# A change to a kernel

A Trainium2 kernel in Tile for eight cores. Each change is traced through the code before it is run; then its result is given, and at the end why.

## The reference

~~~python
import numpy as np
import jax
import jax.numpy as jnp
def _softmax(x, axis=-1):
    return jax.nn.softmax(x, axis=axis)
def _gelu(x):
    return jax.nn.gelu(x, approximate=True)
def _silu(x):
    return jax.nn.silu(x)
def _sigmoid(x):
    return jax.nn.sigmoid(x)
def _layernorm(x, axis=-1, eps=1e-05):
    m = jnp.mean(x, axis=axis, keepdims=True)
    v = jnp.var(x, axis=axis, keepdims=True)
    return (x - m) / jnp.sqrt(v + eps)
def _scatter_add(tgt, idx, src, axis=0):
    return tgt.at[idx].add(src)
def _segment_sum(src, seg, n):
    return jax.ops.segment_sum(src, seg, n)
kernel_name = 'mk_recurrent_d1_jaxref_r8_e9e358'
def setup_float32(seed: int=0):
    np.random.seed(seed)
    _w = jnp.asarray
    def _L0_attn_setup():
        import jax, jax.numpy as jnp
        import numpy as np
        D_MODEL = 128
        NUM_HEADS = 16
        HEAD_DIM = D_MODEL // NUM_HEADS
        WINDOW = 128
        SCALE = HEAD_DIM ** (-0.5)
        key = jax.random.key(0)
        ks = jax.random.split(key, 5)
        B, S = (2, 256)
        x = jax.random.normal(ks[0], (B, S, D_MODEL), dtype=jnp.float32)
        init = lambda k: jax.random.normal(k, (D_MODEL, D_MODEL), dtype=jnp.float32) * D_MODEL ** (-0.5)
        return {'x': x, 'Wq': init(ks[1]), 'Wk': init(ks[2]), 'Wv': init(ks[3]), 'Wo': init(ks[4])}
    _L0_attn_in = _L0_attn_setup()
    def _L0_ffn_setup():
        import jax, jax.numpy as jnp
        import numpy as np
        E, D, F = (8, 128, 512)
        B, S = (4, 256)
        def _layernorm(x, g, b, eps=1e-05):
            mu = jnp.mean(x, axis=-1, keepdims=True)
            var = jnp.var(x, axis=-1, keepdims=True)
            return (x - mu) * jax.lax.rsqrt(var + eps) * g + b
        key = jax.random.key(0)
        ks = jax.random.split(key, 5)
        return {'input_features': jax.random.normal(ks[0], (B, S, D), jnp.float32), 'centroids': jax.random.normal(ks[1], (E, D), jnp.float32) * 0.1, 'ln_g': jnp.ones((E, D), jnp.float32), 'ln_b': jnp.zeros((E, D), jnp.float32), 'w1': jax.random.normal(ks[2], (E, F, D), jnp.float32) * (1.0 / np.sqrt(D).astype(np.float32)), 'b1': jnp.zeros((E, F), jnp.float32), 'w2': jax.random.normal(ks[3], (E, D, F), jnp.float32) * (1.0 / np.sqrt(F).astype(np.float32)), 'b2': jnp.zeros((E, D), jnp.float32)}
    _L0_ffn_in = _L0_ffn_setup()
    _d = {'L0_attn_x': _L0_attn_in['x'], 'L0_attn_Wq': _L0_attn_in['Wq'], 'L0_attn_Wk': _L0_attn_in['Wk'], 'L0_attn_Wv': _L0_attn_in['Wv'], 'L0_attn_Wo': _L0_attn_in['Wo'], 'L0_ffn_centroids': _L0_ffn_in['centroids'], 'L0_ffn_ln_g': _L0_ffn_in['ln_g'], 'L0_ffn_ln_b': _L0_ffn_in['ln_b'], 'L0_ffn_w1': _L0_ffn_in['w1'], 'L0_ffn_b1': _L0_ffn_in['b1'], 'L0_ffn_w2': _L0_ffn_in['w2'], 'L0_ffn_b2': _L0_ffn_in['b2']}
    _x0 = _d['L0_attn_x']
    _d['L0_attn_x'] = jax.random.normal(jax.random.fold_in(jax.random.key(0), 1), (4, 512, 128), dtype=_x0.dtype)
    del _x0
    return _d
def reference_float32(L0_attn_x, L0_attn_Wq, L0_attn_Wk, L0_attn_Wv, L0_attn_Wo, L0_ffn_centroids, L0_ffn_ln_g, L0_ffn_ln_b, L0_ffn_w1, L0_ffn_b1, L0_ffn_w2, L0_ffn_b2):
    def _L0_attn_ref(x, Wq, Wk, Wv, Wo):
        import jax, jax.numpy as jnp
        import numpy as np
        D_MODEL = 128
        NUM_HEADS = 16
        HEAD_DIM = D_MODEL // NUM_HEADS
        WINDOW = 128
        SCALE = HEAD_DIM ** (-0.5)
        B, S, _ = x.shape
        def heads(W):
            return (x @ W.T).reshape(B, S, NUM_HEADS, HEAD_DIM).transpose(0, 2, 1, 3)
        q, k, v = (heads(Wq), heads(Wk), heads(Wv))
        attn = jnp.einsum('bhqd,bhkd->bhqk', q, k) * SCALE
        idx = jnp.arange(S)
        band = jnp.abs(idx[:, None] - idx[None, :]) <= WINDOW
        attn = jnp.where(band[None, None], attn, -jnp.inf)
        attn = jax.nn.softmax(attn, axis=-1)
        out = jnp.einsum('bhqk,bhkd->bhqd', attn, v)
        out = out.transpose(0, 2, 1, 3).reshape(B, S, D_MODEL)
        return out @ Wo.T
    def _L0_ffn_ref(input_features, centroids, ln_g, ln_b, w1, b1, w2, b2):
        import jax, jax.numpy as jnp
        import numpy as np
        E, D, F = (8, 128, 512)
        B, S = (4, 256)
        def _layernorm(x, g, b, eps=1e-05):
            mu = jnp.mean(x, axis=-1, keepdims=True)
            var = jnp.var(x, axis=-1, keepdims=True)
            return (x - mu) * jax.lax.rsqrt(var + eps) * g + b
        Bf, Sf, Df = input_features.shape
        x = input_features.reshape(-1, Df)
        aff = x @ centroids.T
        assign = jnp.argmax(aff, axis=1)
        order = jnp.argsort(assign)
        xs = x[order]
        es = assign[order]
        alpha = jax.nn.sigmoid(jnp.take_along_axis(aff[order], es[:, None], axis=1))
        nE = centroids.shape[0]
        y = jnp.zeros_like(xs)
        for e in range(nE):
            h = _layernorm(xs, ln_g[e], ln_b[e])
            h = jax.nn.relu(h @ w1[e].T + b1[e])
            ye = xs + h @ w2[e].T + b2[e]
            y = y + jnp.where((es == e)[:, None], ye, 0.0)
        out_sorted = alpha * y + (1.0 - alpha) * xs
        inv = jnp.argsort(order)
        return out_sorted[inv].reshape(Bf, Sf, Df)
    x = L0_attn_x
    xn = _layernorm(x, axis=-1)
    s = _L0_attn_ref(xn, L0_attn_Wq, L0_attn_Wk, L0_attn_Wv, L0_attn_Wo)
    g = _silu(_L0_ffn_ref(xn, L0_ffn_centroids, L0_ffn_ln_g, L0_ffn_ln_b, L0_ffn_w1, L0_ffn_b1, L0_ffn_w2, L0_ffn_b2))
    x = x + s * g
    return x
_drawn_inputs = setup_float32
def setup_float32(seed=0):
    import zlib
    import numpy as np
    out = dict(_drawn_inputs(seed))
    spreads = {'L0_ffn_ln_g': (1.0, 0.6),
     'L0_ffn_ln_b': (0.0, 0.8),
     'L0_ffn_b1': (0.0, 0.8),
     'L0_ffn_b2': (0.0, 0.8)}
    factors = {}
    for name, (base, spread) in spreads.items():
        noise = np.random.default_rng([zlib.crc32(name.encode()), seed]).standard_normal(out[name].shape)
        drawn = base * np.exp(spread * noise) if base else spread * noise
        out[name] = jnp.asarray(drawn.astype(out[name].dtype))
    for name, factor in factors.items():
        out[name] = (out[name] * factor).astype(out[name].dtype)
    return out
def setup_inputs():
    return {k: jnp.asarray(v).astype(jnp.bfloat16) for k, v in setup_float32(0).items()}
def reference(**inputs):
    out = reference_float32(**{k: v.astype(jnp.float32) for k, v in inputs.items()})
    return jax.tree.map(lambda v: v.astype(jnp.bfloat16), out)
~~~

## The kernel

This version passes the check below. Lines that stand in the diff are not repeated here, as marked.

~~~python
import numpy as np
import ml_dtypes
import concourse.bass as bass
from concourse import mybir
from concourse.libnrt import PhysicalAddress, logical_to_physical_core_id
from concourse.replica_groups import get_dma_mask_from_physical
from concourse.kernels.custom_comms.mesh import tile_mesh_allgather_device
BF = mybir.dt.bfloat16
F32 = mybir.dt.float32
U32 = mybir.dt.uint32
I32 = mybir.dt.int32
ALU = mybir.AluOpType
ACTF = mybir.ActivationFunctionType
AX = mybir.AxisListType
EPS = 1e-5
SCALE = 8.0 ** -0.5
BIG = 1e30
CAP = 64
SAFE = 64.0
GROUPS = [list(range(8))]
def input_shard_spec():
    all8 = ("core_a", "core_b", "hbm")
    return {
        "L0_attn_x": (("core_a", "core_b"), None, None),
        "L0_ffn_ln_g": (all8, None),
        "L0_ffn_ln_b": (all8, None),
        "L0_ffn_w1": (all8, None, None),
        "L0_ffn_b1": (all8, None),
        "L0_ffn_w2": (all8, None, None),
    }
def kernel(tc, ins, outs):
    nc = tc.nc
    x = ins["L0_attn_x"]
    out = outs[0]
    eye = np.eye(128, dtype=np.float32)
    k_np = np.zeros((128, 476), np.float32)
    k_np[:, 0:128] = eye
    k_np[:, 128:256] = eye[::-1]
    for p in range(128):
        k_np[p, 256 + (p // 8) % 4] = 1.0
    k_np[:, 260:268] = np.arange(8)
    k_np[:, 268:332] = np.arange(1, 65)
    k_np[:, 332:460] = np.triu(np.ones((128, 128)))
    for p in range(128):
        k_np[p, 460 + p // 8] = 1.0
    c_k = nc.inline_tensor(k_np.astype(ml_dtypes.bfloat16), name="c_const")
# ... lines 47 to 62 stand in the diff
        nc.scalar.dma_start(out=cid[:], in_=c_k[:, :])
        ident = cid[:, 0:128]
        iota64 = cid[:, 268:332]
        tri = cid[:, 332:460]
        heads = cid[:, 460:476]
        w1n = sb.tile([128, 4, 128], BF, name="w1n")
        nc.sync.dma_start(out=w1n[:].rearrange("p c d -> p (c d)"), in_=ins["L0_ffn_w1"][0].rearrange("(p c) d -> p (c d)", c=4))
        wnat = sb.tile([128, 4, 128], BF, name="wnat")
        nc.scalar.dma_start(out=wnat[:, 0, :], in_=ins["L0_attn_Wq"][:, :])
        w2n = sb.tile([128, 512], BF, name="w2n")
        nc.sync.dma_start(out=w2n[:], in_=ins["L0_ffn_w2"][0])
        nc.scalar.dma_start(out=wnat[:, 1, :], in_=ins["L0_attn_Wk"][:, :])
        nc.scalar.dma_start(out=wnat[:, 2, :], in_=ins["L0_attn_Wv"][:, :])
        nc.sync.dma_start(out=wnat[:, 3, :], in_=ins["L0_attn_Wo"][:, :])
        gb = sb.tile([128, 2], BF, name="gb")
        nc.gpsimd.dma_start(out=gb[:, 0:1], in_=ins["L0_ffn_ln_g"][0].rearrange("(p o) -> p o", o=1))
        nc.gpsimd.dma_start(out=gb[:, 1:2], in_=ins["L0_ffn_ln_b"][0].rearrange("(p o) -> p o", o=1))
        b1r = sb.tile([1, 512], BF, name="b1r")
        nc.gpsimd.dma_start(out=b1r[:], in_=ins["L0_ffn_b1"][:, :])
        cent = sb.tile([8, 128], BF, name="cent")
        nc.gpsimd.dma_start(out=cent[:], in_=ins["L0_ffn_centroids"][:, :])
        b2n = sb.tile([8, 128], BF, name="b2n")
        nc.gpsimd.dma_start(out=b2n[:], in_=ins["L0_ffn_b2"][:, :])
        E = mybir.EngineType
        order = tc.manual_schedule(engines={E.PE, E.Activation, E.DVE, E.Pool})
# ... lines 88 to 98 stand in the diff
        nc.sync.dma_start(out=xe[0:64, :], in_=x[0][bass.ds(sh * 384, 128), :].rearrange("(p t) d -> p (t d)", t=2))
        nc.sync.dma_start(out=xe[64:128, :], in_=x[0][bass.ds(sh * 128 + 128, 128), :].rearrange("(p t) d -> p (t d)", t=2))
        ones = sb.tile([128, 128], BF, name="ones")
        nc.vector.memset(ones[:], 1.0)
        on128 = sb.tile([1, 128], BF, name="on128")
# ... lines 104 to 109 stand in the diff
        xs = [xa, xb_, xc]
        st = sb.tile([128, 3, 6], F32, name="st")
        mv = sb.tile([128, 3, 2], F32, name="mv")
        for b in range(3):
            nc.vector.bn_stats(st[:, b, :], xs[b])
        for b in range(3):
            nc.vector.bn_aggr(mv[:, b, :], st[:, b, :])
        vv = sb.tile([128, 5], F32, name="vv")
        nc.vector.tensor_scalar_add(vv[:, 0:3], mv[:, :, 1], EPS)
        nc.vector.tensor_scalar(out=vv[:, 3:5], in0=mv[:, 0:2, 1], scalar1=1.0 + EPS, scalar2=EPS + EPS * EPS, op0=ALU.mult, op1=ALU.add)
        rr = sb.tile([128, 5], F32, name="rr")
        nc.scalar.activation(rr[:], vv[:], ACTF.Ln)
        nc.scalar.activation(rr[:], rr[:], ACTF.Exp, scale=-0.5)
        cf = sb.tile([128, 12], F32, name="cf")
# ... lines 124 to 194 stand in the diff
        nc.vector.tensor_copy(centT[:], aps[:, 768:776])
# ... lines 196 to 203 stand in the diff
        def keep_ge(ap, sign, n):
            nc.gpsimd.affine_select(out=ap, in_=ap, pattern=[[0, n], [-sign, 128]], base=0, channel_multiplier=sign,
# ... lines 206 to 225 stand in the diff
                    h = 4 * (2 * gp + gi) + m
                    pv(P, gi, 0, 0, 0, h)
                    pv(P, gi, 384, 1, 1, h)
# ... lines 229 to 277 stand in the diff
        def vcopy(vps):
            nc.vector.tensor_copy(vaug[:, :, :, 0:8], vps[:, 0:384].rearrange("p (b h c) -> p b h c", b=3, h=16))
        mx = sb.tile([128, 2, 8], F32, name="mx")
        mi = sb.tile([128, 2, 8], U32, name="mi")
        al = sb.tile([128, 2], F32, name="al")
        mif = sb.tile([128, 2], F32, name="mif")
        oneh = sb.tile([128, 2, 8], BF, name="oneh")
        wgt = sb.tile([128, 2, 8], BF, name="wgt")
        wgT = sb.tile([8, 256], BF, name="wgT")
        ra = sb.tile([128, 2], F32, name="ra")
        u1 = sb.tile([128, 2, 128], BF, name="u1")
        posm = sb.tile([128, 2, 8], BF, name="posm")
        sel = sb.tile([128, 2, 8, 64], BF, name="sel")
# ... lines 291 to 443 stand in the diff
            mm = sb.tile([128, 2, 16], F32, name="mm")
            nm = sb.tile([128, 2, 16], BF, name="nm")
# ... lines 446 to 452 stand in the diff
                nc.tensor.matmul(S[:, 1, 0:384], lhsT=qm[r, m, 128:256], rhs=kT[r, 0:384], start=True, stop=False, **mk)
                nc.tensor.matmul(S[:, 1, 0:128], lhsT=ident, rhs=nu[:], start=False, stop=False, **mk)
# ... lines 455 to 473 stand in the diff
            uT = sb.tile([128, 256], BF, name="uT")
            ng = sb.tile([128, 256], BF, name="ng")
            nc.vector.tensor_copy(uT[:], tp2[:, 0:256])
# ... lines 477 to 483 stand in the diff
                hL = wkp.tile([128, 4, 256], BF, name="P")
                nc.vector.tensor_scalar_max(hL[:], H[:], 0.0)
                for c in range(4):
                    for t in range(2):
                        nc.tensor.matmul(yps[:, t * 128:(t + 1) * 128], lhsT=hL[:, c, t:256:2], rhs=wall2[:, e, c * 128:(c + 1) * 128],
                                         start=False, stop=False, skip_group_check=True)
            gate()
            combine()
        with cond.Else():
            combine()
        order.__exit__(None, None, None)
        with tc.collective(replica_groups=GROUPS, shared_outs=[every[:]], sems=1, stream="out") as cc_:
            recv = cc_.sems[0]
            for arm in tc.SwitchCoreId([mybir.EngineType.Pool], n=512):
                rank = arm.logical % 8
                dst = PhysicalAddress.from_phys(
                    logical_to_physical_core_id(arm.logical - rank, arm.node_id_4), node_id=arm.node_id_4)
                if rank != 0:
                    mask = get_dma_mask_from_physical(arm.pa.phys, dst.phys)
                    for b in range(2):
                        d = 64 * (b ^ (rank & 1))
                        cc_.remote_dma(every[d:d + 64, rank - 1, :], res[64 * b:64 * b + 64, :], remote_sem=recv, dma_engine_mask=mask,
                                       pid=dst.pnc, routing_id=dst.rid)
                else:
                    cc_.wait_entry_barrier(synchronizes=[every[:]])
                    n_inc = 0
                    for r in range(1, 8):
                        src = logical_to_physical_core_id(arm.logical + r, arm.node_id_4)
                        n_inc += 2 * bin(get_dma_mask_from_physical(src, arm.pa.phys)).count("1")
                    cc_.wait_inc(recv, n_inc, acquire=[every[:]])
        orow = out[:, :, :].rearrange("a s d -> (a s) d").rearrange("(k p t) d -> p k (t d)", p=128, t=2)
        nc.scalar.dma_start(out=orow[:, 0, :], in_=res[:])
        nc.sync.dma_start(out=orow[:, 1:8, :], in_=every[:])
~~~

## The check

Each version is built for the chip and then run in the instruction-level simulator with its race detector on. The run must end, and the outputs must be finite and agree with the reference within bounds. A version can fail by a data race, a semaphore race, a deadlock, NaN or inf, wrong values, a read of memory that it has not written, or a refusal by the build. The simulator fills memory that was never written with NaN and refuses most reads of bytes that still belong to an earlier tile. Tile gives a tile its slot at its first write; tiles of one tag take their slots in the order in which the code first writes them, while other ready work may be reordered; a deadlock over slots is found when the kernel is built. The race detector takes semaphore waits and drains, with what follows from them, as order. Queue order serves between TensorE's matmuls and transposes, except in the row-tile case below; on another engine it does not order a compute instruction's write after an earlier compute instruction's read, whatever the distance. It also counts as data races, when nothing orders them, two engines on one PSUM bank and 32-partition quadrant, reads included; two matmuls from different row tiles of one tiling mode into one bank and quadrant; and two Pool instructions in which different Q7 cores both read or both write the same 16 partitions, the cores being counted from each operand's start partition. A wait on an engine's compute instruction covers its earlier compute instructions. Most reads of SBUF or PSUM bytes last written under another tensor's name are refused, padding included.

## Change 1, to the kernel above

~~~diff
--- before.py
+++ after.py
@@ -47,16 +47,14 @@
     nc.scalar.preload_act_table_set("natural_log_exp_and_others")
     with (
         tc.tile_pool(name="sb", bufs=1) as sb,
-        tc.tile_pool(name="wp", bufs=4) as wkp,
-        tc.tile_pool(name="wh", bufs=4) as wkh,
-        tc.psum_pool(name="pss", bufs=2) as pss,
-        tc.psum_pool(name="psh", bufs=2) as psh,
-        tc.psum_pool(name="acc", bufs=1) as acc,
+        tc.tile_pool(name="wp", bufs=10) as wkp,
+        tc.tile_pool(name="wh", bufs=2) as wkh,
+        tc.psum_pool(name="ps", bufs=1) as ps,
     ):
-        def stile(shape, dt, name):
-            return pss.tile(shape, dt, name=name, tag="s")
-        def htile(shape, dt, name):
-            return psh.tile(shape, dt, name=name, tag="h")
+        def pair(tag, shape, dt, name):
+            return ps.tile(shape, dt, name=name, tag=tag)
+        def bank(tag, shape, dt, name):
+            return ps.tile(shape, dt, name=name, tag=tag)
         x4 = sb.tile([128, 4, 128], BF, name="x4")
         nc.sync.dma_start(out=x4[:], in_=x[0].rearrange("(k p) d -> p k d", p=128))
         cid = sb.tile([128, 476], BF, name="cid")
@@ -88,11 +86,9 @@
         order.__enter__()
         zeros = sb.tile([128, 512], BF, name="zeros")
         nc.vector.memset(zeros[:], 0.0)
-        ops = acc.tile([128, 512], F32, name="ops")
-        yacc = acc.tile([128, 4, 128], F32, name="yacc")
-        yflat = yacc[:].rearrange("p q d -> p (q d)")
+        warm = bank("y", [128, 512], F32, "warm")
         for i in range(7):
-            nc.tensor.matmul(yflat, lhsT=zeros[:, 0:128], rhs=zeros[:], start=True, stop=True, skip_group_check=True)
+            nc.tensor.matmul(warm[:], lhsT=zeros[:, 0:128], rhs=zeros[:], start=True, stop=True, skip_group_check=True)
         vh = nc.vector.partition_id() % 2
         sh = nc.sync.partition_id() % 2
         xe = sb.tile([128, 256], BF, name="xe")
@@ -104,6 +100,8 @@
         nc.vector.memset(on128[:], 1.0 / 128.0)
         vaug = sb.tile([128, 3, 16, 9], BF, name="vaug")
         nc.vector.memset(vaug[:], 1.0)
+        every = sb.tile([128, 7, 256], BF, name="every")
+        nc.vector.memset(every[:], 0.0)
         xa = x4[:, bass.ds(vh * 3, 1), :].rearrange("p o d -> p (o d)")
         xb_ = x4[:, bass.ds(vh + 1, 1), :].rearrange("p o d -> p (o d)")
         xc = x4[:, bass.ds(2 - vh, 1), :].rearrange("p o d -> p (o d)")
@@ -124,71 +122,73 @@
         nc.vector.tensor_copy(cf[:], cid[:, 256:268])
         ij = sb.tile([128, 128], BF, name="ij")
         nc.vector.tensor_copy(ij[:], cid[:, bass.ds(vh * 128, 128)])
-        wps = htile([128, 1024], BF, "wps")
+        wps = pair("a", [128, 2048], BF, "wps")
         for c in range(4):
             nc.tensor.transpose(wps[:, c * 128:(c + 1) * 128], w1n[:, c, :], ident)
         w1t = sb.tile([128, 512], BF, name="w1t")
         nc.vector.tensor_copy(w1t[:], wps[:, 0:512])
+        aps = pair("b", [128, 2048], BF, "aps")
+        for i in range(2):
+            nc.tensor.transpose(aps[:, i * 128:(i + 1) * 128], wnat[:, i, :], ident)
         w2v = w2n[:].rearrange("d (p c) -> d c p", c=4)
         for c in range(4):
-            nc.tensor.transpose(wps[:, 512 + c * 128:512 + (c + 1) * 128], w2v[:, c, :], ident)
-        aps = htile([128, 1024], BF, "aps")
-        for i in range(2):
-            nc.tensor.transpose(aps[:, i * 128:(i + 1) * 128], wnat[:, i, :], ident)
+            nc.tensor.transpose(aps[:, 1024 + c * 128:1152 + c * 128], w2v[:, c, :], ident)
         wt = sb.tile([128, 3, 128], BF, name="wt")
         nc.scalar.preload_act_table_set("exp_and_others")
         z = sb.tile([128, 3, 128], BF, name="z")
-        zps = stile([128, 2048], BF, "zps")
+        zps = pair("c", [128, 2048], BF, "zps")
         for b in range(3):
             nc.vector.tensor_scalar(out=z[:, b, :], in0=xs[b], scalar1=mv[:, b, 0:1], scalar2=rr[:, b:b + 1], op0=ALU.subtract, op1=ALU.mult)
             nc.tensor.transpose(zps[:, b * 128:(b + 1) * 128], z[:, b, :], ij[:])
         nc.vector.tensor_copy(wt[:, 0:2, :].rearrange("p a b -> p (a b)"), aps[:, 0:256])
+        zr = sb.tile([128, 384], BF, name="zr")
+        nc.vector.tensor_copy(zr[:], zps[:, 0:384])
         rat = sb.tile([128, 2], F32, name="rat")
         nc.vector.reciprocal(rat[:], rr[:, 0:2])
         nc.vector.tensor_tensor(out=rat[:], in0=rat[:], in1=rr[:, 3:5], op=ALU.mult)
-        zr = sb.tile([128, 384], BF, name="zr")
-        nc.vector.tensor_copy(zr[:], zps[:, 0:384])
         gbf = sb.tile([128, 2], F32, name="gbf")
         nc.gpsimd.tensor_copy(gbf[:], gb[:])
         gn = sb.tile([128, 1], F32, name="gn")
         nc.gpsimd.tensor_scalar(out=gn[:], in0=gbf[:, 1:2], scalar1=gbf[:, 0:1], scalar2=1.0 / 128.0, op0=ALU.subtract, op1=ALU.mult)
         fold = sb.tile([128, 128], BF, name="fold")
         nc.gpsimd.tensor_scalar(out=fold[:], in0=ident, scalar1=gbf[:, 0:1], scalar2=gn[:], op0=ALU.mult, op1=ALU.add)
-        every = sb.tile([128, 7, 256], BF, name="every")
-        nc.gpsimd.memset(every[:], 0.0)
+        cz = sb.tile([128, 128], BF, name="cz")
+        nc.gpsimd.memset(cz[:], 0.0)
+        mneg = sb.tile([128, 256], BF, name="mneg")
+        nc.gpsimd.affine_select(out=mneg[:, 128:256], in_=cz[:], pattern=[[1, 128]], base=0, channel_multiplier=-1, compare_op=ALU.is_ge, fill=-BIG)
+        nc.gpsimd.affine_select(out=mneg[:, 0:128], in_=cz[:], pattern=[[-1, 128]], base=0, channel_multiplier=1, compare_op=ALU.is_ge, fill=-BIG)
         wsend1 = sb.tile([128, 512], BF, name="wsend1")
         wsend2 = sb.tile([128, 512], BF, name="wsend2")
-        nc.vector.tensor_copy(wsend2[:], wps[:, 512:1024])
-        qk = stile([128, 1024], F32, "qk")
-        nc.tensor.matmul(ops[:, 0:256], lhsT=wt[:, 0, :], rhs=zr[:, 0:256], start=True, stop=True)
-        nc.tensor.matmul(qk[:, 0:384], lhsT=wt[:, 1, :], rhs=zr[:], start=True, stop=True)
+        wf = pair("a", [128, 1024], F32, "wf")
+        nc.tensor.matmul(wf[:, 0:512], lhsT=fold[:], rhs=w1t[:], start=True, stop=False)
+        nc.tensor.matmul(wf[:, 0:512].rearrange("d (c p) -> d c p", c=4), lhsT=on128[:], rhs=b1r[:].rearrange("o (p c) -> o c p", c=4), start=False, stop=True)
+        nc.scalar.copy(wsend1[:], wf[:, 0:512])
+        nc.scalar.copy(wsend2[:], aps[:, 1024:1536])
+        wall1 = sb.tile([128, 8, 512], BF, name="wall1")
+        wall2 = sb.tile([128, 8, 512], BF, name="wall2")
+        coll = tc.collective(replica_groups=GROUPS, shared_outs=[wall1[:], wall2[:]], sems=2)
+        cw = coll.__enter__()
+        i1 = cw.remote_dma_broadcast_einops(wall1[:], wsend1[:], remote_sem=cw.sems[0], repeat="R p f -> S p R f")
+        i2 = cw.remote_dma_broadcast_einops(wall2[:], wsend2[:], remote_sem=cw.sems[1], repeat="R p f -> S p R f")
+        cw.wait_inc(cw.sems[0], i1, acquire=[wall1[:]])
+        cw.wait_inc(cw.sems[1], i2, acquire=[wall2[:]])
+        coll.__exit__(None, None, None)
+        qps = bank("o", [128, 512], F32, "qps")
+        kps = bank("y", [128, 512], F32, "kps")
+        nc.tensor.matmul(kps[:, 0:384], lhsT=wt[:, 1, :], rhs=zr[:], start=True, stop=True)
+        nc.tensor.matmul(qps[:, 0:256], lhsT=wt[:, 0, :], rhs=zr[:, 0:256], start=True, stop=True)
         kT = sb.tile([128, 384], BF, name="kT")
+        qb = sb.tile([128, 256], BF, name="qb")
         qm = sb.tile([128, 4, 256], BF, name="qm")
-        nc.scalar.copy(kT[:], qk[:, 0:384])
-        nc.vector.tensor_scalar(out=qm[:, 0, :], in0=ops[:, 0:256], scalar1=cf[:, 0:1], scalar2=None, op0=ALU.mult)
+        nc.scalar.copy(kT[:, 0:256], kps[:, 0:256])
+        nc.vector.tensor_scalar(out=qm[:, 0, :], in0=qps[:, 0:256], scalar1=cf[:, 0:1], scalar2=None, op0=ALU.mult)
+        nc.scalar.copy(kT[:, 256:384], kps[:, 256:384])
+        nc.scalar.copy(qb[:], qps[:, 0:256])
         for b in range(2):
             nc.tensor.transpose(aps[:, 512 + b * 128:640 + b * 128], z[:, b, :], ident)
         nc.tensor.transpose(aps[:, 768:776], cent[:], ident[0:8, 0:8])
         for i in range(2, 4):
             nc.tensor.transpose(aps[:, i * 128:(i + 1) * 128], wnat[:, i, :], ident)
-        wall1 = sb.tile([128, 8, 512], BF, name="wall1")
-        wall2 = sb.tile([128, 8, 512], BF, name="wall2")
-        sqq = sb.tile([128, 256], BF, name="sqq")
-        def fold_mm():
-            wf = htile([128, 512], F32, "wf")
-            nc.tensor.matmul(wf[:], lhsT=fold[:], rhs=w1t[:], start=True, stop=False)
-            nc.tensor.matmul(wf[:].rearrange("d (c p) -> d c p", c=4), lhsT=on128[:], rhs=b1r[:].rearrange("o (p c) -> o c p", c=4), start=False, stop=True)
-            return wf
-        coll = tc.collective(replica_groups=GROUPS, shared_outs=[wall1[:], wall2[:]], sems=2)
-        cw = coll.__enter__()
-        i2 = cw.remote_dma_broadcast_einops(wall2[:], wsend2[:], remote_sem=cw.sems[0], repeat="R p f -> S p R f")
-        def fold_copy(wf):
-            nc.scalar.copy(wsend1[:], wf[:])
-        def fold_send():
-            i1 = cw.remote_dma_broadcast_einops(wall1[:], wsend1[:], remote_sem=cw.sems[1], repeat="R p f -> S p R f")
-            cw.wait_inc(cw.sems[0], i2, acquire=[wall2[:]])
-            cw.wait_inc(cw.sems[1], i1, acquire=[wall1[:]])
-            coll.__exit__(None, None, None)
         zn = sb.tile([128, 256], BF, name="zn")
         nc.vector.tensor_copy(zn[:], aps[:, 512:768])
         centT = sb.tile([128, 8], BF, name="centT")
@@ -196,8 +196,8 @@
         nc.vector.tensor_copy(wt[:, 2, :], aps[:, 256:384])
         wot = sb.tile([128, 128], BF, name="wot")
         nc.vector.tensor_copy(wot[:], aps[:, 384:512])
-        nc.vector.tensor_tensor(out=qm[:, 1:4, :], in0=ops[:, 0:256].unsqueeze(1).to_broadcast([128, 3, 256]),
-                                in1=cf[:, 1:4].unsqueeze(2).to_broadcast([128, 3, 256]), op=ALU.mult)
+        def qmask(m):
+            nc.vector.tensor_scalar(out=qm[:, m, :], in0=qb[:], scalar1=cf[:, m:m + 1], scalar2=None, op0=ALU.mult)
         def pv(P, gi, c0, kb, qb, h):
             nc.tensor.matmul(ops[:, qb * 144 + h * 9:qb * 144 + h * 9 + 9], lhsT=P[:, gi, c0:c0 + 128], rhs=vaug[:, kb, h, :],
                              start=False, stop=False, skip_group_check=True)
@@ -206,20 +206,21 @@
                                     compare_op=ALU.is_ge, fill=0.0)
         def less_max(S, gi, c0, qb, h, nm):
             nc.tensor.matmul(S[:, gi, c0:c0 + 128], lhsT=nm[:, qb, h:h + 1].to_broadcast([128, 128]), rhs=ident, start=False, stop=True, skip_group_check=True)
-        def unit_ab(m, gp, last=False, nm=None):
-            S = stile([128, 2, 512], F32, "S")
+        def unit_ab(tag, m, gp, pe_mask=False, nm=None):
+            S = pair(tag, [128, 2, 512], F32, "S")
             for kb in range(2):
                 for gi in range(2):
                     r = slice(32 * (2 * gp + gi), 32 * (2 * gp + gi) + 32)
-                    nc.tensor.matmul(S[:, gi, kb * 256:kb * 256 + 256], lhsT=kT[r, kb * 128:kb * 128 + 128], rhs=qm[r, m, :], start=True, stop=(nm is None), skip_group_check=True)
+                    nc.tensor.matmul(S[:, gi, kb * 256:kb * 256 + 256], lhsT=kT[r, kb * 128:kb * 128 + 128], rhs=qm[r, m, :], start=(kb == 0 or not pe_mask), stop=(nm is None), skip_group_check=True)
                     for qb in range(2 if nm is not None else 0):
                         less_max(S, gi, kb * 256 + qb * 128, qb, 4 * (2 * gp + gi) + m, nm)
+            if pe_mask:
+                for gi in range(2):
+                    nc.tensor.matmul(S[:, gi, 128:384], lhsT=ident, rhs=mneg[:], start=False, stop=True, skip_group_check=True)
             P = wkp.tile([128, 2, 512], BF, name="P")
             nc.scalar.activation(P[:], S[:], ACTF.Exp, scale=SCALE)
-            keep_ge(P[:, :, 128:256], 1, 2)
-            if last:
-                nc.vector.tensor_tensor(out=P[:, :, 256:384], in0=P[:, :, 256:384], in1=tri.unsqueeze(1).to_broadcast([128, 2, 128]), op=ALU.mult)
-            else:
+            if not pe_mask:
+                keep_ge(P[:, :, 128:256], 1, 2)
                 keep_ge(P[:, :, 256:384], -1, 2)
             def fin():
                 for gi in range(2):
@@ -229,49 +230,49 @@
                     pv(P, gi, 128, 0, 1, h)
                     pv(P, gi, 256, 1, 0, h)
             return fin
-        def unit_c(gp, nm=None):
-            S = stile([128, 2, 512], F32, "S")
+        def unit_c(tag, gp, pe_mask=False, nm=None):
+            S = pair(tag, [128, 2, 512], F32, "S")
             for m in range(4):
                 for gi in range(2):
                     r = slice(32 * (2 * gp + gi), 32 * (2 * gp + gi) + 32)
-                    nc.tensor.matmul(S[:, gi, m * 128:m * 128 + 128], lhsT=kT[r, 256:384], rhs=qm[r, m, 128:256], start=True, stop=(nm is None), skip_group_check=True)
+                    nc.tensor.matmul(S[:, gi, m * 128:m * 128 + 128], lhsT=kT[r, 256:384], rhs=qm[r, m, 128:256], start=(m == 0 or not pe_mask), stop=(nm is None), skip_group_check=True)
                     if nm is not None:
                         less_max(S, gi, m * 128, 1, 4 * (2 * gp + gi) + m, nm)
+            if pe_mask:
+                for gi in range(2):
+                    nc.tensor.matmul(S[:, gi, :].rearrange("p (m q) -> p m q", m=4), lhsT=ident, rhs=mneg[:, 128:256].unsqueeze(1).to_broadcast([128, 4, 128]), start=False, stop=True, skip_group_check=True)
             P = wkp.tile([128, 2, 512], BF, name="P")
             nc.scalar.activation(P[:], S[:], ACTF.Exp, scale=SCALE)
-            keep_ge(P[:].rearrange("p g (m q) -> p (g m) q", m=4), -1, 8)
+            if not pe_mask:
+                keep_ge(P[:].rearrange("p g (m q) -> p (g m) q", m=4), -1, 8)
             def fin():
                 for gi in range(2):
                     for m in range(4):
                         pv(P, gi, m * 128, 2, 1, 4 * (2 * gp + gi) + m)
             return fin
-        bad = sb.tile([128, 4], F32, name="bad")
+        bad = sb.tile([128, 2], F32, name="bad")
         badb = sb.tile([128, 2], BF, name="badb")
         flag = sb.tile([1, 1], I32, name="flag")
         sqk = sb.tile([128, 384], BF, name="sqk")
-        def bound_k():
-            nc.vector.tensor_tensor(out=sqk[:], in0=kT[:], in1=kT[:], op=ALU.mult)
-        def bound():
-            nks = htile([128, 512], F32, "nks")
-            nc.tensor.matmul(nks[0:16, 0:384], lhsT=heads, rhs=sqk[:], start=True, stop=True)
-            nqs = htile([128, 512], F32, "nqs")
-            nc.tensor.matmul(nqs[0:16, 0:256], lhsT=heads, rhs=sqq[:], start=True, stop=True)
-            nc.vector.tensor_reduce(out=bad[:, 2:3], in_=posm[:].rearrange("p b e -> p (b e)"), op=ALU.max, axis=AX.X)
-            nc.vector.tensor_scalar(out=badb[:, 1:2], in0=bad[:, 2:3], scalar1=CAP + 0.5, scalar2=None, op0=ALU.is_gt)
-            nc.vector.tensor_reduce(out=bad[0:16, 1:2], in_=nks[0:16, 0:384], op=ALU.max, axis=AX.X)
-            nc.vector.tensor_reduce(out=bad[0:16, 0:1], in_=nqs[0:16, 0:256], op=ALU.max, axis=AX.X)
-            nc.vector.tensor_tensor(out=bad[0:16, 3:4], in0=bad[0:16, 0:1], in1=bad[0:16, 1:2], op=ALU.mult)
-            nc.vector.tensor_scalar(out=badb[0:16, 0:1], in0=bad[0:16, 3:4], scalar1=(SAFE / SCALE) ** 2, scalar2=None, op0=ALU.is_gt)
-            return nqs
-        def decide(nqs):
-            nc.tensor.matmul(nqs[0:1, 256:257], lhsT=badb[0:16, 0:1], rhs=ones[0:16, 0:1], start=True, stop=False)
-            nc.tensor.matmul(nqs[0:1, 256:257], lhsT=badb[:, 1:2], rhs=ones[:, 0:1], start=False, stop=True)
-            nc.vector.tensor_scalar(out=flag[:], in0=nqs[0:1, 256:257], scalar1=0.5, scalar2=None, op0=ALU.is_gt)
-        def fill(n):
-            for _ in range(n):
-                nc.tensor.matmul(ops[:, 288:512], lhsT=zeros[:, 0:128], rhs=zeros[:, 0:224], start=False, stop=False, skip_group_check=True)
+        sqq = sb.tile([128, 256], BF, name="sqq")
+        def squares():
+            nc.gpsimd.tensor_tensor(out=sqk[:], in0=kT[:], in1=kT[:], op=ALU.mult)
+            nc.gpsimd.tensor_tensor(out=sqq[:], in0=qb[:], in1=qb[:], op=ALU.mult)
+        def bound_mm(aff):
+            for i, src in enumerate([sqk[:, 0:128], sqk[:, 128:256], sqk[:, 256:384], sqq[:, 0:128], sqq[:, 128:256]]):
+                nc.tensor.matmul(aff[:, 32 + 16 * i:48 + 16 * i], lhsT=src, rhs=heads, start=True, stop=True, skip_group_check=True)
+        def bound(aff):
+            nc.vector.tensor_reduce(out=bad[:, 0:1], in_=aff[:, 32:112], op=ALU.max, axis=AX.X)
+            nc.vector.tensor_reduce(out=bad[:, 1:2], in_=posm[:].rearrange("p b e -> p (b e)"), op=ALU.max, axis=AX.X)
+            nc.vector.tensor_scalar(out=badb[:, 0:1], in0=bad[:, 0:1], scalar1=SAFE / SCALE, scalar2=None, op0=ALU.is_gt)
+            nc.vector.tensor_scalar(out=badb[:, 1:2], in0=bad[:, 1:2], scalar1=CAP + 0.5, scalar2=None, op0=ALU.is_gt)
+        def decide_mm():
+            for i in range(2):
+                nc.tensor.matmul(ops[0:1, 510:511], lhsT=badb[:, i:i + 1], rhs=ones[:, 0:1], start=False, stop=(i == 1), skip_group_check=True)
+        def decide():
+            nc.vector.tensor_scalar(out=flag[:], in0=ops[0:1, 510:511], scalar1=0.5, scalar2=None, op0=ALU.is_gt)
         def vproj():
-            vps = htile([128, 512], F32, "vps")
+            vps = bank("o", [128, 512], F32, "vps")
             for b in range(3):
                 nc.tensor.matmul(vps[:, b * 128:(b + 1) * 128], lhsT=zr[:, b * 128:(b + 1) * 128], rhs=wt[:, 2, :], start=True, stop=True)
             return vps
@@ -291,153 +292,175 @@
         selT = sb.tile([128, 4, 2, 128], BF, name="selT")
         usl = sb.tile([128, 512], BF, name="usl")
         iota8 = cf[:, 4:12].unsqueeze(1).to_broadcast([128, 2, 8])
-        def route0():
-            aff = yflat
+        def aff_mm():
+            aff = bank("y", [128, 512], F32, "aff")
             for b in range(2):
                 nc.tensor.matmul(aff[:, b * 8:(b + 1) * 8], lhsT=zn[:, b * 128:(b + 1) * 128], rhs=centT[:], start=True, stop=True)
+            return aff
+        def route0(aff):
             for b in range(2):
                 nc.vector.max(mx[:, b, :], aff[:, b * 8:(b + 1) * 8])
             for b in range(2):
                 nc.vector.max_index(mi[:, b, :], mx[:, b, :], aff[:, b * 8:(b + 1) * 8])
             nc.vector.tensor_copy(mif[:], mi[:, :, 0])
             nc.vector.tensor_tensor(out=oneh[:], in0=iota8, in1=mif[:].unsqueeze(2).to_broadcast([128, 2, 8]), op=ALU.is_equal)
-            return aff
         def route1(aff):
             nc.tensor.matmul(aff[:, 16:24], lhsT=tri, rhs=oneh[:, 0, :], start=True, stop=True)
             nc.tensor.matmul(aff[:, 24:32], lhsT=ones[:], rhs=oneh[:, 0, :], start=True, stop=False)
             nc.tensor.matmul(aff[:, 24:32], lhsT=tri, rhs=oneh[:, 1, :], start=False, stop=True)
+        def route2(aff):
             nc.vector.tensor_tensor(out=posm[:], in0=aff[:, 16:32].rearrange("p (b e) -> p b e", b=2), in1=oneh[:], op=ALU.mult)
+        def route3():
+            nc.vector.tensor_scalar(out=al[:], in0=al[:], scalar1=0.5, scalar2=0.5, op0=ALU.mult, op1=ALU.add)
+            nc.vector.tensor_tensor(out=ra[:], in0=rat[:], in1=al[:], op=ALU.mult)
+            for b in range(2):
+                nc.gpsimd.tensor_scalar(out=u1[:, b, :], in0=z[:, b, :], scalar1=ra[:, b:b + 1], scalar2=al[:, b:b + 1], op0=ALU.mult, op1=ALU.add)
+        def route4():
             for b in range(2):
                 nc.vector.tensor_tensor(out=sel[:, b], in0=iota64.unsqueeze(1).to_broadcast([128, 8, 64]),
                                         in1=posm[:, b, :].unsqueeze(2).to_broadcast([128, 8, 64]), op=ALU.is_equal)
-        def route2():
-            nc.vector.tensor_scalar(out=al[:], in0=al[:], scalar1=0.5, scalar2=0.5, op0=ALU.mult, op1=ALU.add)
-            nc.vector.tensor_tensor(out=ra[:], in0=rat[:], in1=al[:], op=ALU.mult)
-            for b in range(2):
-                nc.gpsimd.tensor_scalar(out=u1[:, b, :], in0=z[:, b, :], scalar1=ra[:, b:b + 1], scalar2=al[:, b:b + 1], op0=ALU.mult, op1=ALU.add)
-            nc.vector.tensor_tensor(out=wgt[:], in0=oneh[:], in1=al[:].unsqueeze(2).to_broadcast([128, 2, 8]), op=ALU.mult)
-        def slots():
-            ups = htile([128, 512], F32, "ups")
+        def slots_mm():
+            ups = bank("y", [128, 512], F32, "ups")
             for b in range(2):
                 nc.tensor.matmul(ups[:], lhsT=u1[:, b, :], rhs=sel[:, b].rearrange("p e s -> p (e s)"), start=(b == 0), stop=(b == 1))
+            return ups
+        def slots(ups):
             nc.vector.tensor_copy(usl[:], ups[:])
-        def selt():
-            tps = htile([128, 4, 2, 128], BF, "tps")
+        def selt_mm():
+            tps = bank("y", [128, 4, 2, 128], BF, "tps")
             for q in range(4):
                 for b in range(2):
                     nc.tensor.transpose(tps[:, q, b, :], sel[:, b, 2 * q:2 * q + 2, :].rearrange("p e s -> p (e s)"), ident)
+            return tps
+        def selt(tps):
             nc.vector.tensor_copy(selT[:], tps[:])
-        def wgtt():
-            wgps = htile([128, 1024], BF, "wgps")
+        def wgtt_mm():
+            nc.vector.tensor_tensor(out=wgt[:], in0=oneh[:], in1=al[:].unsqueeze(2).to_broadcast([128, 2, 8]), op=ALU.mult)
+            wgps = bank("y", [128, 1024], BF, "wgps")
             for b in range(2):
                 nc.tensor.transpose(wgps[0:8, b * 128:(b + 1) * 128], wgt[:, b, :], ident)
+            return wgps
+        def wgtt(wgps):
             nc.vector.tensor_copy(wgT[:], wgps[0:8, 0:256])
-        def expert(c):
-            hp = htile([128, 512], F32, "hp")
-            for e in range(8):
-                nc.tensor.matmul(hp[:, e * 64:(e + 1) * 64], lhsT=wall1[:, e, c * 128:(c + 1) * 128], rhs=usl[:, e * 64:(e + 1) * 64], start=True, stop=True)
-            hT = wkh.tile([128, 512], BF, name="hT")
+        def expert1(tag, c):
+            hp = pair(tag, [128, 2, 512], F32, "hp")
+            for i in range(2):
+                for e in range(8):
+                    nc.tensor.matmul(hp[:, i, e * 64:(e + 1) * 64], lhsT=wall1[:, e, (c + i) * 128:(c + i + 1) * 128], rhs=usl[:, e * 64:(e + 1) * 64], start=True, stop=True)
+            return hp
+        def relu(hp):
+            hT = wkh.tile([128, 2, 512], BF, name="hT")
             nc.vector.tensor_scalar_max(hT[:], hp[:], 0.0)
-            def fin():
+            return hT
+        def expert2(hT, c):
+            for i in range(2):
                 for e in range(8):
                     o = 64 * (e % 2)
-                    nc.tensor.matmul(yacc[o:o + 64, e // 2, :], lhsT=hT[:, e * 64:(e + 1) * 64], rhs=wall2[:, e, c * 128:(c + 1) * 128],
+                    nc.tensor.matmul(yacc[o:o + 64, e // 2, :], lhsT=hT[:, i, e * 64:(e + 1) * 64], rhs=wall2[:, e, (c + i) * 128:(c + i + 1) * 128],
                                      start=False, stop=False, skip_group_check=True)
-            return fin
-        ov = ops[:, 0:288].rearrange("p (b h c) -> p b h c", b=2, h=16)
         rl = sb.tile([128, 2, 16], F32, name="rl")
         on = sb.tile([128, 2, 16, 8], BF, name="on")
         oT = sb.tile([128, 256], BF, name="oT")
+        ysl = sb.tile([128, 4, 128], BF, name="ysl")
+        th = sb.tile([128, 256], F32, name="th")
+        w = sb.tile([128, 256], F32, name="w")
+        gt = sb.tile([128, 256], F32, name="gt")
+        res = sb.tile([128, 256], BF, name="res")
         def normalize(half):
             hs = slice(8 * half, 8 * half + 8)
             nc.vector.reciprocal(rl[:, :, hs], ov[:, :, hs, 8])
             nc.vector.tensor_tensor(out=on[:, :, hs], in0=ov[:, :, hs, 0:8], in1=rl[:, :, hs].unsqueeze(3).to_broadcast([128, 2, 8, 8]), op=ALU.mult)
         def mix():
-            otps = stile([128, 2048], BF, "otps")
+            otps = pair("b", [128, 2048], BF, "otps")
             for b in range(2):
                 nc.tensor.transpose(otps[:, b * 128:(b + 1) * 128], on[:, b].rearrange("p h c -> p (h c)"), ij[:])
             nc.vector.tensor_copy(oT[:], otps[:, 0:256])
-        f0 = unit_ab(0, 0)
-        aff = route0()
-        nc.scalar.activation(al[:], mx[:, :, 0], ACTF.Tanh, scale=0.5)
-        nc.scalar.activation(sqq[:], ops[:, 0:256], ACTF.Square)
-        route2()
-        f1 = unit_ab(0, 1)
-        wf = fold_mm()
-        fold_copy(wf)
-        fold_send()
-        vps = vproj()
-        vcopy(vps)
-        f2 = unit_ab(1, 0)
-        nc.tensor.matmul(ops[:], lhsT=zeros[:, 0:128], rhs=zeros[:], start=True, stop=True, skip_group_check=True)
-        route1(aff)
-        f0()
-        f3 = unit_ab(2, 0)
-        f1()
-        f4 = unit_ab(3, 0)
-        slots()
-        f2()
-        f5 = unit_c(0)
-        selt()
-        bound_k()
-        f3()
-        f6 = unit_ab(1, 1)
-        wgtt()
-        nqs = bound()
-        f4()
-        f7 = unit_c(1)
-        nc.tensor.matmul(yflat, lhsT=zeros[:, 0:128], rhs=zeros[:], start=True, stop=True, skip_group_check=True)
-        f5()
-        f8 = unit_ab(2, 1)
-        decide(nqs)
-        normalize(0)
-        e0 = expert(0)
-        f6()
-        e1 = expert(1)
-        e0()
-        f9 = unit_ab(3, 1, True)
-        e2 = expert(2)
-        f7()
-        e1()
-        e3 = expert(3)
-        e2()
-        f8()
-        e3()
-        ysl = sb.tile([128, 4, 128], BF, name="ysl")
-        nc.vector.tensor_copy(ysl[:], yacc[:])
-        f9()
-        yps = htile([128, 512], F32, "yps")
-        for t in range(2):
-            y = yps[:, t * 128:(t + 1) * 128]
-            nc.tensor.matmul(y, lhsT=zn[:, t:256:2], rhs=ident, start=(t == 0), stop=False, skip_group_check=True)
-            nc.tensor.matmul(y, lhsT=wgT[:, t:256:2], rhs=b2n[:], start=False, stop=False, skip_group_check=True)
-            for q in range(4):
-                nc.tensor.matmul(y, lhsT=selT[:, q].rearrange("s b t -> s (b t)")[:, t:256:2], rhs=ysl[:, q, :], start=False, stop=(q == 3), skip_group_check=True)
-        th = sb.tile([128, 256], F32, name="th")
-        w = sb.tile([128, 256], F32, name="w")
-        sps = stile([128, 1024], F32, "sps")
+        def zero(t):
+            nc.tensor.matmul(t, lhsT=zeros[:, 0:128], rhs=zeros[:], start=True, stop=True, skip_group_check=True)
+        def y_mm():
+            for t in range(2):
+                y = yps[:, t * 128:(t + 1) * 128]
+                nc.tensor.matmul(y, lhsT=zn[:, t:256:2], rhs=ident, start=(t == 0), stop=False, skip_group_check=True)
+                nc.tensor.matmul(y, lhsT=wgT[:, t:256:2], rhs=b2n[:], start=False, stop=False, skip_group_check=True)
+                for q in range(4):
+                    nc.tensor.matmul(y, lhsT=selT[:, q].rearrange("s b t -> s (b t)")[:, t:256:2], rhs=ysl[:, q, :], start=False, stop=(q == 3), skip_group_check=True)
         def gate():
             nc.scalar.activation(th[:], yps[:, 0:256], ACTF.Tanh, scale=0.5)
             nc.vector.scalar_tensor_tensor(out=w[:], in0=th[:], scalar=1.0, in1=yps[:, 0:256], op0=ALU.add, op1=ALU.mult)
         def project():
             for t in range(2):
                 nc.tensor.matmul(sps[:, t * 128:(t + 1) * 128], lhsT=oT[:, t:256:2], rhs=wot[:], start=True, stop=True)
-        gt = sb.tile([128, 256], F32, name="gt")
-        res = sb.tile([128, 256], BF, name="res")
         def combine():
             nc.vector.scalar_tensor_tensor(out=gt[:], in0=sps[:, 0:256], scalar=0.5, in1=w[:], op0=ALU.mult, op1=ALU.mult)
             nc.vector.tensor_tensor(out=res[:], in0=gt[:], in1=xe[:], op=ALU.add)
+        squares()
+        f0 = unit_ab("a", 0, 0)
+        f1 = unit_ab("c", 0, 1)
+        aff = aff_mm()
+        vps = vproj()
+        qmask(1)
+        route0(aff)
+        vcopy(vps)
+        nc.scalar.activation(al[:], mx[:, :, 0], ACTF.Tanh, scale=0.5)
+        route1(aff)
+        bound_mm(aff)
+        f2 = unit_ab("b", 1, 0)
+        route2(aff)
+        route3()
+        ops = bank("o", [128, 512], F32, "ops")
+        ov = ops[:, 0:288].rearrange("p (b h c) -> p b h c", b=2, h=16)
+        zero(ops[:])
+        bound(aff)
+        route4()
+        f3 = unit_ab("a", 1, 1)
+        f0()
+        qmask(2)
+        f4 = unit_ab("c", 2, 0)
+        ups = slots_mm()
+        slots(ups)
+        f1()
+        f5 = unit_ab("b", 2, 1)
+        qmask(3)
+        tps = selt_mm()
+        selt(tps)
+        h0 = expert1("a", 0)
+        f2()
+        t0 = relu(h0)
+        f6 = unit_ab("c", 3, 0)
+        wgps = wgtt_mm()
+        wgtt(wgps)
+        f3()
+        yacc = bank("y", [128, 4, 128], F32, "yacc")
+        zero(yacc[:].rearrange("p q d -> p (q d)"))
+        f7 = unit_c("b", 0, True)
+        expert2(t0, 0)
+        f4()
+        f8 = unit_c("c", 1, True)
+        h2 = expert1("a", 2)
+        t2 = relu(h2)
+        f5()
+        f9 = unit_ab("b", 3, 1, True)
+        f6()
+        decide_mm()
+        decide()
+        expert2(t2, 2)
+        f7()
+        normalize(0)
+        nc.scalar.copy(ysl[:], yacc[:])
+        f8()
+        f9()
         normalize(1)
+        yps = bank("y", [128, 512], F32, "yps")
+        sps = pair("a", [128, 1024], F32, "sps")
+        y_mm()
         mix()
         gate()
         project()
         rv = nc.values_load(flag[0:1, 0:1], engines=(E.PE, E.Activation, E.DVE, E.Pool), min_val=0, max_val=1)
         with tc.If(rv > 0) as cond:
-            cz = sb.tile([128, 128], BF, name="cz")
             nl = sb.tile([128, 128], BF, name="nl")
             nu = sb.tile([128, 128], BF, name="nu")
             na = sb.tile([128, 128], BF, name="na")
-            nc.gpsimd.memset(cz[:], 0.0)
             nc.gpsimd.memset(na[:], -BIG)
             nc.gpsimd.affine_select(out=nl[:], in_=cz[:], pattern=[[-1, 128]], base=0, channel_multiplier=1, compare_op=ALU.is_ge, fill=-BIG)
             nc.gpsimd.affine_select(out=nu[:], in_=cz[:], pattern=[[1, 128]], base=0, channel_multiplier=-1, compare_op=ALU.is_ge, fill=-BIG)
@@ -446,7 +469,7 @@
             mk = dict(skip_group_check=True)
             for h in range(16):
                 m, r = h % 4, slice(32 * (h // 4), 32 * (h // 4) + 32)
-                S = stile([128, 2, 512], F32, "S")
+                S = pair("bc"[h % 2], [128, 2, 512], F32, "S")
                 nc.tensor.matmul(S[:, 0, 256:384], lhsT=ident, rhs=na[:], start=True, stop=True, **mk)
                 nc.tensor.matmul(S[:, 0, 0:256], lhsT=qm[r, m, 0:128], rhs=kT[r, 0:256], start=True, stop=False, **mk)
                 nc.tensor.matmul(S[:, 0, 128:256], lhsT=ident, rhs=nl[:], start=False, stop=True, **mk)
@@ -455,19 +478,19 @@
                 nc.tensor.matmul(S[:, 1, 256:384], lhsT=ident, rhs=nl[:], start=False, stop=True, **mk)
                 nc.vector.tensor_reduce(out=mm[:, :, h], in_=S[:, :, 0:384], op=ALU.max, axis=AX.X)
             nc.vector.tensor_scalar(out=nm[:], in0=mm[:], scalar1=-1.0, scalar2=None, op0=ALU.mult)
-            nc.tensor.matmul(ops[:], lhsT=zeros[:, 0:128], rhs=zeros[:], start=True, stop=True, skip_group_check=True)
+            zero(ops[:])
             for m in range(4):
                 for gp in range(2):
-                    unit_ab(m, gp, nm=nm)()
+                    unit_ab("bc"[gp], m, gp, nm=nm)()
             for gp in range(2):
-                unit_c(gp, nm=nm)()
+                unit_c("bc"[gp], gp, nm=nm)()
             normalize(0)
             normalize(1)
             mix()
             project()
             lost = sb.tile([128, 2, 8], BF, name="lost")
             nc.vector.tensor_scalar(out=lost[:], in0=posm[:], scalar1=CAP + 0.5, scalar2=None, op0=ALU.is_gt)
-            tp2 = stile([128, 2048], BF, "tp2")
+            tp2 = pair("b", [128, 2048], BF, "tp2")
             for b in range(2):
                 nc.tensor.transpose(tp2[:, b * 128:(b + 1) * 128], u1[:, b, :], ident)
                 nc.tensor.transpose(tp2[0:8, 256 + b * 128:384 + b * 128], lost[:, b, :], ident)
@@ -477,7 +500,7 @@
             nc.vector.memset(ng[:], 0.0)
             nc.vector.tensor_scalar(out=ng[0:8, :], in0=tp2[0:8, 256:512], scalar1=BIG, scalar2=BIG, op0=ALU.mult, op1=ALU.subtract)
             for e in range(8):
-                H = stile([128, 4, 256], F32, "H")
+                H = pair("bc"[e % 2], [128, 4, 256], F32, "H")
                 for c in range(4):
                     nc.tensor.matmul(H[:, c, :], lhsT=ident[:, e:e + 1].to_broadcast([128, 128]), rhs=ng[:], start=True, stop=False)
                     nc.tensor.matmul(H[:, c, :], lhsT=wall1[:, e, c * 128:(c + 1) * 128], rhs=uT[:], start=False, stop=True)
~~~

### Trace

1. The diff, hunk by hunk.
- Pools: `wp` goes to 10 bufs and `wh` to 2. One PSUM pool `ps` has bufs=1 and tags a, b, c (two banks each), o and y (one each).
- `ops`/`yacc` at the top are replaced by `warm` in y. `every` is now zeroed by VectorE.
- Setup: `wps` in a, `aps` in b, `zps` in c, `wf` in a, then the collective. `kps` (y), `qps` (o), `kT` in two pieces, new `qb` and `mneg`, and `cz` moved up from the fallback arm.
- `qmask(m)` replaces the wide multiply. `unit_ab`/`unit_c` take a tag and `pe_mask`.
- The bound moves into `aff[:, 32:112]`, and the flag into `ops[0:1, 510:511]`.
- Routing and experts are split into matmul and VectorE parts, experts by pairs of c. The main sequence is reordered, and the fallback arm uses tags b and c.

2. Space. Tags a, b, c hold 4 KiB per partition (`[128, 2048]` BF or `[128, 1024]` F32), o and y 2 KiB. The sum is 3·2+2 = 8 banks, exactly PSUM. `tps` is 4·2·128·2 = 2048 bytes, one bank. In SBUF `P` is 2 KiB by 10 and `hT` 2 KiB by 2, a small growth.

3. Does any single-slot tag wait for a reader issued later? Each chain is followed in code order.
- a: `wps` (read into `w1t`), `wf` (`wsend1` copy), S of f0 (Exp), S of f3, h0 (`relu`), h2 (`relu`), `sps`. Each reader precedes the next first write: `h2 = expert1("a", 2)` follows `t0 = relu(h0)`.
- b: `aps`, f2, f5, f7, f9, `otps`. The last readers of `aps` are the `wot` copy and the `wsend2` copy, both before f2.
- c: `zps` (`zr`), f1, f4, f6, f8.
- o: `qps` (`qm` 0, `qb`), `vps` (`vcopy`), `ops`; `vcopy(vps)` precedes `ops = bank("o", ...)`.
- y: `warm`, `kps`, `aff`, `ups`, `tps`, `wgps`, `yacc`, `yps`. `bound(aff)` precedes `slots_mm`, and the `ysl` copy precedes `y_mm`.
Every edge points forward in the manual order, so no slot cycle forms.

4. `P` slots: f0 to f9 are ten tiles in ten slots. The fallback arm reuses them after each `fin`. `hT` has t0 and t2 only.

5. Does masking inside PSUM accumulate on the right bits? In `unit_ab("b", 3, 1, True)`, kb=0 has `start=(kb == 0 or not pe_mask)` True. The Trainium skill's PSUM page says that a first matmul clears the bits of the whole 2 KiB bank over the quadrants written; each `S[:, gi]` is one bank and M=128. kb=0 sets columns 0:256. kb=1 has start False, finds clear bits on 256:512 and overwrites. The mask matmul on 128:384 then finds all bits set and adds. With start True at kb=1 the bits of 128:256 would have been lost, but that is not the code. `unit_c`: m=0 starts, m=1 to 3 overwrite, and the mask adds over 512 columns.

6. Mask sense. `keep_ge(P[:, :, 128:256], 1, 2)` keeps p−q ≥ 0; `mneg[:, 0:128]` uses `[[-1, 128]]` with multiplier 1, the same. Columns 256:384 keep q−p ≥ 0, as `mneg[:, 128:256]` does with `[[1, 128]]`, −1. `unit_c` masked with sign −1 and uses `mneg[:, 128:256]`. Exp of −3.5e29 is 0 and finite. `mneg` is written by Pool from `cz`, zeroed before it.

7. Row tiles. `kT[r]` with gi=0 and gi=1 uses different 32-row tiles but different banks. All four m, or both kb, of one gi share a row tile. The mask matmul has K=128, a different tiling mode, so it is outside the counted pair. Reuse of the bank by another head group (f0 rows 0–63, f3 rows 64–127) is separated by the Exp read.

8. PSUM two-engine sharing. ScalarE copies `qb` from `qps` while VectorE forms `qm[:, 0, :]` from it: is a read pair on one bank ordered? Both touch one tensor, and Tile serializes any same-bank pair of two engines within a tensor. `aps` is likewise one tensor: `wsend2` reads its second bank (element 1024 is byte 2048) while VectorE and the later transposes use the first.

9. Flag. `zero(ops[:])` writes all 512 columns with start True, so bits are set and data is 0. `pv` touches 0:288 with start False, and `decide_mm` adds into column 510. No start occurs in that bank before `decide()`. `badb` is written on all 128 partitions by `bound`. Limit: 64·√8 ≈ 181 on each squared norm, implying the former product bound; typical squared norms are near 8, so no spurious trigger appears.

10. `bound_mm` starts inside `aff` after `route1`. Could it clear an open group? The 24:32 group is finished by its second matmul, and clearing bits leaves data, so `route2` reads intact 16:32. Columns 32+16i run to 112, all written before the reduce.

11. q masks: `qmask(1)` precedes f2, f3; `qmask(2)` f4, f5; `qmask(3)` f6, and f7 to f9 follow. The parameter `qb` in `pv` hides the tile only there. `qm` 0 comes from `qps`; `cf` is F32.

12. Heads. h = 4(2gp+gi)+m; gp=0 gives heads 0–7 from f0, f2, f4, f6, f7, all called before `normalize(0)`. gp=1 uses f1, f3, f5, f8, f9, all before `normalize(1)`. `expert2(t0, 0)` and `expert2(t2, 2)` cover c=0..3, after `zero(yacc...)`, and `ysl` follows both.

13. Collective. Sends now both precede both waits, with `i1` on `sems[0]` and `i2` on `sems[1]`, each waited with its own count. Waiting before `squares()` holds up later Pool work only if waits sit on Pool; the sends need `fold`, `wf`, `wsend1` and `wsend2`, none of which needs later Pool work. `every` is zeroed on VectorE and is in `shared_outs`.

14. Operands. Pool's `squares` reads only SBUF, all operands starting at partition 0, so cores keep their own partitions. `route2`, `gate` and `combine` each take one PSUM input. The 128-partition `badb`, F32 scalars and N ≤ 512 are legal. Copy, Exp and Tanh serve after the `exp_and_others` preload. The closures over `ops`, `ov`, `yacc`, `yps`, `sps` run after their assignments. In the fallback arm `unit_ab(..., nm=nm)` leaves `pe_mask` False, so starts are as before, and `cz` is still available.

15. Weighing: no fault was found. The riskiest new access is the −BIG accumulation into bits left by 32-row matmuls, closed by `start=(kb == 0 or not pe_mask)`. The single-slot y chain comes next, closed by the order `bound(aff)` before `slots_mm()`. The forecast is a pass; the remaining doubt is builder behaviour around the mixed-row accumulation and the earlier collective waits.

Verdict before the run: it passes the check (chance of passing: 82 in 100).

### Result

The version passed the check.

## Why change 1 passed

A near version gave wrong values:

~~~text
AssertionError: relative error 3.193731e-02 > 2e-2
assert 0.03193731346762562 < 0.02
~~~

From that version to this one:

~~~diff
--- before.py
+++ after.py
@@ -212,5 +212,5 @@
                 for gi in range(2):
                     r = slice(32 * (2 * gp + gi), 32 * (2 * gp + gi) + 32)
-                    nc.tensor.matmul(S[:, gi, kb * 256:kb * 256 + 256], lhsT=kT[r, kb * 128:kb * 128 + 128], rhs=qm[r, m, :], start=True, stop=(nm is None), skip_group_check=True)
+                    nc.tensor.matmul(S[:, gi, kb * 256:kb * 256 + 256], lhsT=kT[r, kb * 128:kb * 128 + 128], rhs=qm[r, m, :], start=(kb == 0 or not pe_mask), stop=(nm is None), skip_group_check=True)
                     for qb in range(2 if nm is not None else 0):
                         less_max(S, gi, kb * 256 + qb * 128, qb, 4 * (2 * gp + gi) + m, nm)
@@ -236,5 +236,5 @@
                 for gi in range(2):
                     r = slice(32 * (2 * gp + gi), 32 * (2 * gp + gi) + 32)
-                    nc.tensor.matmul(S[:, gi, m * 128:m * 128 + 128], lhsT=kT[r, 256:384], rhs=qm[r, m, 128:256], start=True, stop=(nm is None), skip_group_check=True)
+                    nc.tensor.matmul(S[:, gi, m * 128:m * 128 + 128], lhsT=kT[r, 256:384], rhs=qm[r, m, 128:256], start=(m == 0 or not pe_mask), stop=(nm is None), skip_group_check=True)
                     if nm is not None:
                         less_max(S, gi, m * 128, 1, 4 * (2 * gp + gi) + m, nm)
~~~

The change could most easily have broken in the new in-PSUM mask. `nc.tensor.matmul(S[:, gi, 128:384], lhsT=ident, rhs=mneg[:], start=False, ...)` must add to scores that two matmuls wrote: kb=0 to columns 0:256, kb=1 to 256:512 of the same 2 KiB bank.

The rule is on the Trainium skill's PSUM page: a start matmul clears the has_written bits of the whole bank in the quadrants it writes, leaving the data; a later matmul without start overwrites where the bit is clear.

With `start=(kb == 0 or not pe_mask)`, kb=1 starts nothing. It finds clear bits on 256:512, overwrites and sets them, and the mask adds over all of 128:384. In `unit_c`, `start=(m == 0 or not pe_mask)` does the same for the four 128-column pieces.

The near version had `start=True` on each piece. kb=1 then cleared the bits of 0:256, so on 128:256 the mask overwrote the scores: 0 where kept, -BIG elsewhere. Exp gave weight 1 in place of the true one. In `unit_c` columns 0:384 suffered, three of four heads. Only f7, f8 and f9 use the mask, so the result stayed finite and near: `relative error 3.193731e-02 > 2e-2`. The message names no lines, but these two are the only ones that differ.

On a chip. No chip run of this version is shown, and a pass in the simulator leaves that open.

The trace in hindsight. Step 5 decided it, and named the fault of the near version for `unit_ab` ("the bits of 128:256 would have been lost"). The recounts hold: eight banks, ten `P` tiles, heads 0–7 from f0, f2, f4, f6, f7, and 64·√8 ≈ 181.

Step 13 left open where the waits sit ("only if waits sit on Pool"). The settled fact closes it: `wait_inc` holds no engine by default; later accesses to the acquired `wall1` and `wall2` wait.

The doubt over mixed-row accumulation is settled for the simulator. Whether the fallback arm ran is not shown; step 9 expects no trigger.

To carry over. When a matmul is added that accumulates onto a PSUM bank filled in pieces, check that no later piece in that bank and those quadrants starts before the addition onto an earlier piece; a later start clears the earlier pieces' bits, and the addition then overwrites them.
